# A change to a kernel

A Trainium2 kernel in Tile for eight cores. Each change is traced through the code before it is run; then its result is given, and at the end why.

## The inputs

From the reference program:

~~~python
kernel_name = 'mk_audio_tower_d1_tok_audfeat768_r4_790319'
~~~

The reference program's inputs, by name, type and shape, before any split over the cores:

~~~text
x: bfloat16 [64, 125, 192]
L0_tok_W_w: bfloat16 [192, 192]
L0_tok_W_b: bfloat16 [192]
L0_tok_b: bfloat16 [192]
L0_tok_V_w: bfloat16 [1, 192]
L0_tok_V_b: bfloat16 [1]
L0_tok_P_w: bfloat16 [192, 192]
L0_tok_P_b: bfloat16 [192]
L0_attn_w_q: bfloat16 [8, 192, 96]
L0_attn_w_k: bfloat16 [8, 192, 96]
L0_attn_w_v: bfloat16 [8, 192, 96]
L0_attn_w_o: bfloat16 [8, 96, 192]
L0_attn_rel_emb: bfloat16 [8, 199, 96, 1]
L0_ffn_gate_weight: bfloat16 [8, 192]
L0_ffn_gate_bias: bfloat16 [8]
L0_ffn_w1: bfloat16 [8, 128, 192]
L0_ffn_w2: bfloat16 [8, 192, 128]
L0_ffn_w3: bfloat16 [8, 128, 192]
L0_ffn_sw1: bfloat16 [128, 192]
L0_ffn_sw2: bfloat16 [192, 128]
L0_ffn_sw3: bfloat16 [128, 192]
~~~

## The kernel

This version passes the check below.

~~~python
import concourse.bass as bass
from concourse import mybir
from contextlib import ExitStack
BF = mybir.dt.bfloat16
F32 = mybir.dt.float32
HF = mybir.dt.float16
A = mybir.ActivationFunctionType
OP = mybir.AluOpType
X = mybir.AxisListType.X
NB = 8
S = 125
D = 192
H = 8
DH = 96
NP = 61
E = 8
T = NB * NP
HT = T // 2
SCALE = DH ** -0.5
AXES = ("core_a", "core_b", "hbm")
def input_shard_spec():
    spec = {"x": (AXES, None, None)}
    for n in ("L0_attn_w_q", "L0_attn_w_k", "L0_attn_w_v", "L0_attn_w_o", "L0_ffn_w1", "L0_ffn_w2", "L0_ffn_w3"):
        spec[n] = (AXES, None, None)
    return spec
def kernel(tc, ins, outs):
    nc = tc.nc
    V, S_, G, PE = nc.vector, nc.scalar, nc.gpsimd, nc.tensor
    group = [list(range(8))]
    ET = mybir.EngineType
    with ExitStack() as ctx:
        cst = ctx.enter_context(tc.tile_pool(name="cst", bufs=1))
        wrk = ctx.enter_context(tc.tile_pool(name="wrk", bufs=2))
        psp = ctx.enter_context(tc.tile_pool(name="psp", bufs=7, space=bass.MemoryType.PSUM))
        psa = ctx.enter_context(tc.tile_pool(name="psa", bufs=1, space=bass.MemoryType.PSUM))
        drm = ctx.enter_context(tc.tile_pool(name="drm", bufs=1, space=bass.MemoryType.DRAM))
        ctx.enter_context(tc.manual_schedule(engines={ET.PE, ET.Activation, ET.DVE, ET.Pool}))
        def mm():
            return psp.tile([128, 512], F32, name="mm")
        def tp(dt=BF):
            return psp.tile([128, 1024], dt, name="tp", tag="mm")
        def sb(shape, dt, name):
            return cst.tile(shape, dt, name=name)
        xr = sb([125, 2, 4, D], BF, "xr")
        xs = ins["x"].rearrange("b s d -> (b s) d").rearrange("(hf r j) d -> hf r j d", hf=2, j=4)
        wW = sb([96, 2, D], BF, "wW")
        rows = sb([8, D], BF, "rows")
        brow = sb([3, D], BF, "brow")
        w3_ = sb([96, 3, 2, DH], BF, "w3_")
        wo = sb([96, D], BF, "wo")
        wP = sb([96, 2, D], BF, "wP")
        w13 = sb([128, 2, 2, D], BF, "w13")
        w2 = sb([96, 2, 2, 128], BF, "w2")
        rel = sb([128, H, DH], BF, "rel")
        gb = sb([128, E], BF, "gb")
        nc.sync.dma_start(out=xr[0:112, 0], in_=xs[0, 0:112])
        nc.scalar.dma_start(out=xr[112:125, 0], in_=xs[0, 112:125])
        nc.sync.dma_start(out=xr[0:112, 1], in_=xs[1, 0:112])
        nc.sync.dma_start(out=brow[0:1, :], in_=ins["L0_tok_W_b"][None, :])
        nc.sync.dma_start(out=brow[1:2, :], in_=ins["L0_tok_b"][None, :])
        nc.sync.dma_start(out=brow[2:3, :], in_=ins["L0_tok_V_w"][:, :])
        nc.scalar.dma_start(out=wW[:], in_=ins["L0_tok_W_w"].rearrange("(c p) t -> p c t", c=2))
        tiny = sb([1, 2], F32, "tiny")
        V.memset(tiny[:], 0.0)
        S_.activation(tiny[:], tiny[:], A.Tanh)
        nc.scalar.dma_start(out=rel[:], in_=ins["L0_attn_rel_emb"][:, 36:164, :, :].rearrange("h r d o -> r h (d o)"))
        for i, n in enumerate(("L0_attn_w_q", "L0_attn_w_k", "L0_attn_w_v")):
            nc.sync.dma_start(out=w3_[:, i], in_=ins[n][0].rearrange("(c p) d -> p c d", c=2))
        nc.sync.dma_start(out=wo[:], in_=ins["L0_attn_w_o"][0])
        def moe_loads(k, eng):
            n = ("L0_ffn_w1", "L0_ffn_w3", "L0_ffn_w2") if k == 0 else ("L0_ffn_sw1", "L0_ffn_sw3", "L0_ffn_sw2")
            a, b, c = (ins[i][0] if k == 0 else ins[i][:, :] for i in n)
            eng.dma_start(out=w13[:, k, 0], in_=a)
            eng.dma_start(out=w13[:, k, 1], in_=b)
            eng.dma_start(out=w2[:, k], in_=c.rearrange("(c p) i -> p c i", c=2))
        moe_loads(0, nc.sync)
        nc.sync.dma_start(out=rows[:], in_=ins["L0_ffn_gate_weight"][:, :])
        ident = sb([128, 128], BF, "ident")
        idh = sb([128, 128], HF, "idh")
        maskT = sb([128, S], BF, "maskT")
        mhalf = sb([128, 4], F32, "mhalf")
        xTB = sb([128, 1000], BF, "xTB")
        PTB = sb([128, D], BF, "PTB")
        WTB = sb([128, D], BF, "WTB")
        xP = sb([S, NB, 194], HF, "xP")
        xPl = sb([S, NB, D], HF, "xPl")
        V.memset(ident[:], 0.0)
        wz = sb([128, 512], BF, "wz")
        V.memset(wz[:], 0.0)
        V.memset(WTB[64:128, :], 0.0)
        V.memset(PTB[64:128, :], 0.0)
        V.memset(maskT[:], 0.0)
        V.memset(xTB[64:128, :], 0.0)
        V.memset(xTB[64:65, :], 1.0)
        V.memset(mhalf[:], -0.5)
        V.memset(xP[:, :, 192:194], 1.0)
        G.dma_start(out=xr[112:125, 1], in_=xs[1, 112:125])
        G.dma_start(out=wP[:], in_=ins["L0_tok_P_w"].rearrange("(c p) t -> p c t", c=2))
        G.dma_start(out=PTB[64:65, :], in_=ins["L0_tok_P_b"][None, :])
        G.affine_select(out=ident[:], in_=ident[:], compare_op=OP.not_equal, fill=1.0, base=0,
                        pattern=[[-1, 128]], channel_multiplier=1)
        for q in (0, 64):
            m = maskT[q:q + 64, :]
            G.affine_select(out=m, in_=m, compare_op=OP.is_ge, fill=-1e30, base=0, pattern=[[1, S]], channel_multiplier=-2)
            G.affine_select(out=m, in_=m, compare_op=OP.is_ge, fill=-1e30, base=3, pattern=[[-1, S]], channel_multiplier=2)
        G.dma_start(out=gb[:], in_=ins["L0_ffn_gate_bias"][None, :].to_broadcast([128, E]))
        tA = sb([128, T], HF, "tA")
        tE = sb([128, T], HF, "tE")
        tO = sb([128, T], HF, "tO")
        t2A = sb([128, T], HF, "t2A")
        t2E = sb([128, T], HF, "t2E")
        t2O = sb([128, T], HF, "t2O")
        brev = sb([128, H, NP], HF, "brev")
        sel = sb([128, 128], BF, "sel")
        perm = sb([128, 2, 2, 122], HF, "perm")
        tri = sb([128, E, E], F32, "tri")
        gb2 = sb([128, E], F32, "gb2")
        Pm = [sb([128, H, 64], HF, f"Pm{i}") for i in range(4)]
        def pool_consts_a():
            G.memset(tE[64:128, :], 0.0)
            G.memset(tO[0:64, :], 0.0)
            G.memset(brev[:], 0.0)
            G.memset(sel[:], 0.0)
            for o in (0, 64):
                G.affine_select(out=sel[:, o:o + 61], in_=sel[:, o:o + 61], compare_op=OP.not_equal, fill=1.0,
                                base=-60, pattern=[[1, 61]], channel_multiplier=1)
            for q in Pm:
                G.memset(q[:, :, 61:64], 0.0)
        def pool_consts_b():
            G.memset(t2E[64:128, :], 0.0)
            G.memset(t2O[0:64, :], 0.0)
            G.memset(perm[:], 0.0)
            for i in range(2):
                v = perm[i * 64:i * 64 + 61]
                G.affine_select(out=v, in_=v, compare_op=OP.not_equal, fill=1.0, base=i * 61,
                                pattern=[[122, 2], [-1, 2], [-2, 122]], channel_multiplier=1)
            G.tensor_tensor(gb2[:], gb[:], gb[:], OP.add)
            G.memset(tri[:], 1.0)
            G.affine_select(out=tri[:], in_=tri[:], compare_op=OP.is_gt, fill=0.0, base=0,
                            pattern=[[1, E], [-1, E]], channel_multiplier=0)
        pool_consts_a()
        moe_loads(1, nc.gpsimd)
        def fill(n):
            w = psa.tile([128, 512], F32, name="warm", tag="acc")
            for i in range(n):
                PE.matmul(w[:], wz[:, 0:128], wz[:], start=True, stop=True)
        fill(6)
        smT = sb([128, 2, 8], BF, "smT")
        bias = sb([128, 2], F32, "bias")
        WTA = sb([128, D], BF, "WTA")
        PTA = sb([128, D], BF, "PTA")
        xTA = sb([128, 1000], BF, "xTA")
        def wtrans(src, tA_, tB_):
            t = tp()
            for c in range(2):
                PE.transpose(t[:, c * 96:c * 96 + 96], src[:, c, 0:128], ident[0:96, 0:96])
            for c in range(2):
                PE.transpose(t[0:64, 192 + c * 96:288 + c * 96], src[:, c, 128:192], ident[0:96, 0:96])
            V.tensor_copy(tA_[:], t[:, 0:192])
            V.tensor_copy(tB_[0:64, :], t[0:64, 192:384])
        def rtrans(src, n):
            t = tp()
            PE.transpose(t[:, 0:n], src[0:n, 0:128], ident[0:n, 0:n])
            PE.transpose(t[0:64, 16:16 + n], src[0:n, 128:192], ident[0:n, 0:n])
            PE.transpose(t[64:128, 16:16 + n], src[0:n, 128:192], ident[0:n, 0:n])
            return t
        for hf in range(2):
            ta = tp()
            tb = tp()
            cs_ = slice(hf * 500, hf * 500 + 500)
            for j in range(4):
                PE.transpose(ta[:, j * 126:j * 126 + S], xr[:, hf, j, 0:128], ident[0:S, 0:S])
            for j in range(4):
                PE.transpose(tb[0:64, j * 126:j * 126 + S], xr[:, hf, j, 128:192], ident[0:S, 0:S])
            V.tensor_copy(xTA[:, cs_].rearrange("p (r j) -> p j r", j=4),
                          ta[:, 0:504].rearrange("p (j r) -> p j r", j=4)[:, :, 0:S])
            dst, src = (xTB[0:64, cs_].rearrange("p (r j) -> p j r", j=4),
                        tb[0:64, 0:504].rearrange("p (j r) -> p j r", j=4)[:, :, 0:S])
            S_.copy(dst, src)
            if hf == 0:
                wtrans(wW, WTA, WTB)
        vrep = sb([128, 2, 64], BF, "vrep")
        t = rtrans(brow, 3)
        tv_ = t[:, 0:32].rearrange("p (a b) -> p a b", a=2)
        V.tensor_reduce(bias[:], tv_[:, :, 0:2], X, OP.add)
        V.tensor_copy(vrep[:], tv_[:, :, 2:3].to_broadcast([128, 2, 64]))
        def xproj(b2):
            p = mm()
            for i in range(2):
                c = slice((b2 * 2 + i) * S, (b2 * 2 + i) * S + S)
                PE.matmul(p[0:S, i * D:(i + 1) * D], xTA[:, c], PTA[:], start=True, stop=False)
                PE.matmul(p[0:S, i * D:(i + 1) * D], xTB[:, c], PTB[:], start=False, stop=True)
            bs, pv = slice(b2 * 2, b2 * 2 + 2), p[0:S, 0:2 * D].rearrange("p (a d) -> p a d", a=2)
            S_.copy(xP[:, bs, 0:192], pv)
            los[b2] = pv
        los = {}
        def xproj_lo(b2):
            bs = slice(b2 * 2, b2 * 2 + 2)
            V.tensor_tensor(xPl[:, bs, :], los[b2], xP[:, bs, 0:192], OP.subtract)
        ATA = sb([128, 1000], HF, "ATA")
        ATB = sb([128, 2, 250], HF, "ATB")
        def at(hf):
            cs_ = slice(hf * 500, hf * 500 + 500)
            p = mm()
            PE.matmul(p[:, 0:500], WTA[:, 0:128], xTA[:, cs_], start=True, stop=False)
            PE.matmul(p[:, 0:500], WTB[:, 0:128], xTB[:, cs_], start=False, stop=True)
            S_.activation(ATA[:, cs_], p[:, 0:500], A.Tanh, bias=bias[:, 0:1])
        def atB(hf):
            pB = mm()
            for w, xx, st in ((WTA, xTA, True), (WTB, xTB, False)):
                for i in range(2):
                    c = hf * 500 + i * 250
                    PE.matmul(pB[i * 64:i * 64 + 64, 0:250], w[:, 128:192], xx[:, c:c + 250], start=st, stop=not st)
            return pB
        def atB_act(hf, pB):
            S_.activation(ATB[:, hf, :], pB[:, 0:250], A.Tanh, bias=bias[:, 1:2])
        mineA = sb([128, 576], HF, "mineA")
        mineE = sb([128, 576], BF, "mineE")
        shW = sb([128, 576], BF, "shW")
        qkv = sb([96, 3, D], BF, "qkv")
        attnW = sb([128, H, 576], HF, "attnW")
        moeW = sb([128, E, 576], BF, "moeW")
        cc1 = tc.collective(replica_groups=group, shared_outs=[attnW[:], moeW[:]], sems=2)
        cc = cc1.__enter__()
        def headw():
            p = mm()
            PE.matmul(p[:, 0:192], qkv[:, 1, 0:128], qkv[:, 0, :], start=True, stop=True)
            PE.matmul(p[:, 192:384], qkv[:, 2, 0:128], wo[:], start=True, stop=True)
            p2 = mm()
            PE.matmul(p2[0:64, 0:192], qkv[:, 1, 128:192], qkv[:, 0, :], start=True, stop=True)
            PE.matmul(p2[64:128, 0:192], qkv[:, 2, 128:192], wo[:], start=True, stop=True)
            S_.copy(mineA[:, 0:384], p[:, 0:384])
            S_.copy(mineA[:, 384:576], p2[:, 0:192])
            i1 = cc.remote_dma_broadcast_einops(attnW[:], mineA[:], remote_sem=cc.sems[0], repeat="R p f -> S p R f")
            return i1
        def expw(k):
            t = tp()
            for i in range(2):
                PE.transpose(t[:, i * 128:i * 128 + 128], w13[:, k, i, 0:128], ident[:])
                PE.transpose(t[:, 384 + i * 96:480 + i * 96], w2[:, k, i, :], ident[0:96, 0:96])
            for i in range(2):
                PE.transpose(t[i * 64:i * 64 + 64, 256:384], w13[:, k, i, 128:192], ident[:])
            return t
        eb = sb([S, 2, 2, 128], HF, "eb")
        ebT = sb([128, 2, 2, S], HF, "ebT")
        bands = {}
        def band_mm(hf):
            pl = mm()
            bands[hf] = pl
            PE.matmul(pl[:, 0:250], ident[:], maskT[:, None, :].to_broadcast([128, 2, S]), start=True, stop=False)
            for i in range(2):
                c = hf * 500 + i * 250
                PE.matmul(pl[i * 64:i * 64 + 64, 0:250], vrep[:, 0, :], ATA[:, c:c + 250], start=False, stop=False)
            for i in range(2):
                r = slice(i * 64, i * 64 + 64)
                PE.matmul(pl[r, 0:250], vrep[r, 1, :], ATB[r, hf, :], start=False, stop=True)
        def band_max(hf):
            nm = wrk.tile([128, 2], F32, name="nm")
            V.tensor_reduce(nm[:], bands[hf][:, 0:250].rearrange("p (b t) -> p b t", b=2), X, OP.max, negate=True)
            return nm
        def band_ex(hf, nm):
            for j in range(2):
                S_.activation(ebT[:, hf, j, :], bands[hf][:, j * S:j * S + S], A.Exp, bias=nm[:, j:j + 1])
        def band2(hf):
            t = tp(HF)
            for j in range(2):
                PE.transpose(t[0:S, j * 128:j * 128 + 128], ebT[:, hf, j, :], idh[:])
            V.tensor_copy(eb[:, hf].rearrange("p j q -> p (j q)"), t[0:S, 0:256])
        def stats(src, n):
            st = wrk.tile([128, 6], F32, name="st", bufs=4)
            V.bn_stats(st[0:n], src)
            return st
        def layernorm(srcs, dsts, n, sts=None):
            mv = wrk.tile([128, 2, 2], F32, name="mv")
            sts = sts or [stats(srcs[g], n) for g in range(2)]
            for g in range(2):
                V.bn_aggr(mv[0:n, g, :], sts[g][0:n])
            ve = wrk.tile([128, 2], F32, name="ve")
            V.tensor_scalar(ve[0:n], mv[0:n, :, 1], 1e-5, None, OP.add)
            rs = wrk.tile([128, 2], F32, name="rs")
            G.tensor_tensor(rs[0:n], ve[0:n], mhalf[0:n, 0:2], OP.pow)
            yield
            for g in range(2):
                V.tensor_scalar(dsts[g], srcs[g], mv[0:n, g, 0:1], rs[0:n, g:g + 1], OP.subtract, OP.mult)
        h = sb([128, 4, D], F32, "h")
        hh = sb([128, 4, D], HF, "hh")
        hl = sb([128, 4, D], HF, "hl")
        xn = sb([128, 4, D], HF, "xn")
        u = sb([128, 12, T], HF, "u")
        Y = sb([128, 12, T], HF, "Y")
        h2 = sb([122, 4, D], F32, "h2")
        x2 = sb([122, 4, D], HF, "x2")
        def run(gen):
            for _ in gen:
                pass
        def tokens(f):
            gs_ = (2 * f, 2 * f + 1)
            ps, sts = [], []
            de = wrk.tile([128, 2], F32, name="de")
            rd = wrk.tile([128, 2], F32, name="rd")
            mv = wrk.tile([128, 2, 2], F32, name="mv1")
            for g in gs_:
                p = mm()
                for i in range(2):
                    b = g * 2 + i
                    w = eb[:, b // 4, b % 2, b % 4 // 2 * 64:b % 4 // 2 * 64 + 64]
                    PE.matmul(p[i * 64:i * 64 + 64, 0:193], w, xP[:, b, 0:193], start=True, stop=False)
                    PE.matmul(p[i * 64:i * 64 + 64, 0:192], w, xPl[:, b, :], start=False, stop=True)
                ps.append(p)
            yield
            for k in range(2):
                sts.append(stats(ps[k][:, 0:192], 128))
                V.tensor_copy(de[:, k:k + 1], ps[k][:, 192:193])
            for k in range(2):
                V.bn_aggr(mv[:, k, :], sts[k][:])
            ve = wrk.tile([128, 2], F32, name="ve1")
            V.scalar_tensor_tensor(ve[:], de[:], 1e-5, de[:], OP.mult, OP.mult)
            V.tensor_tensor(ve[:], ve[:], mv[:, :, 1], OP.add)
            rs = wrk.tile([128, 2], F32, name="rs1")
            G.tensor_tensor(rs[:], ve[:], mhalf[:, 0:2], OP.pow)
            V.reciprocal(rd[:], de[:])
            yield
            for k, g in enumerate(gs_):
                V.tensor_scalar(xn[:, g, :], ps[k][:, 0:192], mv[:, k, 0:1], rs[:, k:k + 1], OP.subtract, OP.mult)
            yield
            t = tp(HF)
            for k in range(2):
                g = 2 * f + k
                PE.transpose(t[:, k * 128:k * 128 + 128], xn[:, g, 0:128], idh[:])
            for k in range(2):
                g = 2 * f + k
                PE.transpose(t[0:64, 256 + k * 128:384 + k * 128], xn[:, g, 128:192], idh[:])
                PE.transpose(t[64:128, 256 + k * 128:384 + k * 128], xn[:, g, 128:192], idh[:])
            fs = slice(f * HT, f * HT + HT)
            tv = t[:, 0:512].rearrange("p (c b q) -> p c b q", c=2, b=4)
            V.tensor_copy(tA[:, fs].rearrange("p (b q) -> p b q", b=4), tv[:, 0, :, 0:61])
            V.tensor_copy(tE[0:64, fs].rearrange("p (b q) -> p b q", b=4), tv[0:64, 1, :, 0:61])
            V.tensor_copy(tO[64:128, fs].rearrange("p (b q) -> p b q", b=4), tv[64:128, 1, :, 0:61])
            for k, g in enumerate(gs_):
                S_.activation(h[:, g, :], ps[k][:, 0:192], A.Identity, scale=rd[:, k:k + 1])
        def hsplit(f):
            ff = slice(2 * f, 2 * f + 2)
            G.tensor_copy(hh[:, ff, :], h[:, ff, :])
            G.tensor_tensor(hl[:, ff, :], h[:, ff, :], hh[:, ff, :], OP.subtract)
        es = sb([128, H], F32, "es")
        esb = sb([128, H], HF, "esb")
        def posbias0(a, b):
            V.tensor_reduce(es[:, a:b], rel[:, a:b, :], X, OP.add)
            if b == H:
                V.tensor_scalar(esb[:], es[:], 1.0 / SCALE, None, OP.mult)
        def posbias1():
            t = tp(HF)
            PE.transpose(t[0:8, 0:128], esb[:], idh[:])
            est = sb([8, 128], HF, "est")
            S_.copy(est[:], t[0:8, 0:128])
            esd = drm.tile([8, 128], HF, name="esd")
            nc.sync.dma_start(out=esd[:], in_=est[:])
            base = esd[:, :]
            for i0, n in ((0, 48), (48, 13)):
                src = bass.AP(tensor=base.tensor, offset=base.offset + i0 + 3, ap=[[1, n], [128, H], [1, NP]])
                nc.sync.dma_start(out=brev[i0:i0 + n], in_=src)
        at(0)
        atB_act(0, atB(0))
        posbias0(0, 4)
        wtrans(wP, PTA, PTB)
        V.tensor_copy(idh[:], ident[:])
        at(1)
        posbias0(4, 8)
        band_mm(0)
        nm0 = band_max(0)
        band_ex(0, nm0)
        t = tp()
        for i in range(3):
            for c in range(2):
                PE.transpose(t[0:96, i * D + c * 96:i * D + c * 96 + 96], w3_[:, i, c, :], ident[0:96, 0:96])
        V.tensor_copy(qkv[:].rearrange("p a b -> p (a b)"), t[0:96, 0:576])
        xproj(0)
        xproj(1)
        pB1 = atB(1)
        band2(0)
        xproj_lo(0)
        xproj_lo(1)
        inc1 = headw()
        atB_act(1, pB1)
        t0, t1 = tokens(0), tokens(1)
        next(t0)
        xproj(2)
        xproj(3)
        band_mm(1)
        next(t0)
        te = [expw(0), expw(1)]
        S_.copy(mineE[:], te[0][:, 0:576])
        fill(1)
        next(t0)
        nm1 = band_max(1)
        band_ex(1, nm1)
        run(t0)
        posbias1()
        S_.copy(shW[:], te[1][:, 0:576])
        cc.wait_inc(cc.sems[0], inc1, acquire=[attnW[:]])
        VB = sb([128, 4, D], HF, "VB")
        aw = attnW[:].rearrange("p (a two) f -> p two a f", two=2)
        nc.sync.dma_start(out=VB[0:64], in_=aw[64:128, 0, :, 384:576])
        nc.sync.dma_start(out=VB[64:128], in_=aw[64:128, 1, :, 384:576])
        def uproj(f, jj, eng):
            fs = slice(f * HT, f * HT + HT)
            p = mm()
            for k in range(2):
                j = jj * 2 + k
                o = p[:, k * HT:k * HT + HT]
                if j < 8:
                    PE.matmul(o, attnW[:, j, 0:128], tA[:, fs], start=True, stop=False)
                    PE.matmul(o, attnW[:, j, 384:512], tE[:, fs], start=False, stop=True)
                else:
                    for c, (ws, tt) in enumerate((((128, 192), tA), ((512, 576), tE))):
                        for i in range(2):
                            hd = (j - 8) * 2 + i
                            PE.matmul(p[i * 64:i * 64 + 64, k * HT:k * HT + HT], attnW[:, hd, ws[0]:ws[1]], tt[:, fs],
                                      start=(c == 0), stop=(c == 1))
            ov, iv = u[:, jj * 2:jj * 2 + 2, fs], p[:, 0:T].rearrange("p (a t) -> p a t", a=2)
            if eng is None:
                V.tensor_copy(ov[:, 0], iv[:, 0])
                S_.copy(ov[:, 1], iv[:, 1])
            elif eng is V:
                V.tensor_copy(ov, iv)
            else:
                S_.copy(ov, iv)
        def sprod(g):
            p = mm()
            pv = p[:, 0:488]
            PE.matmul(pv, sel[:], brev[:].rearrange("p h k -> p (h k)"), start=True, stop=False)
            cbs = [slice((g * 2 + i) * 61, (g * 2 + i) * 61 + 61) for i in range(2)]
            for i in range(2):
                PE.matmul(p[i * 64:i * 64 + 61, 0:488], tA[:, cbs[i]], u[:, 0:8, cbs[i]], start=False, stop=False)
            for par, tt in ((0, tE), (1, tO)):
                for i in range(2):
                    ph = p[i * 64:i * 64 + 61, 0:488].rearrange("p (a two k) -> p two a k", two=2, k=61)
                    PE.matmul(ph[:, par], tt[:, cbs[i]], u[:, 8:12, cbs[i]], start=False, stop=(par == 1))
            return p
        def softmax(g, p):
            p3 = p[:, 0:488].rearrange("p (h k) -> p h k", h=H)
            mx = wrk.tile([128, H], BF, name="mx")
            V.tensor_reduce(mx[:], p3, X, OP.max, negate=True)
            return mx
        def expo(p, mx):
            PE.matmul(p[:, 0:488], ident[:], mx[:, :, None].to_broadcast([128, H, NP]), start=False, stop=True, skip_group_check=True)
            ex = wrk.tile([128, H, NP], HF, name="ex")
            S_.activation(ex[:], p[:, 0:488].rearrange("p (h k) -> p h k", h=H), A.Exp, scale=SCALE)
            return ex
        def softmax2(g, ex, eng=G):
            den = wrk.tile([128, H], F32, name="den")
            V.tensor_reduce(den[:], ex[:], X, OP.add)
            V.reciprocal(den[:], den[:])
            eng.tensor_tensor(Pm[g][:, :, 0:61], ex[:], den[:, :, None].to_broadcast([128, H, NP]), OP.mult)
        PTs = {}
        def ptrans(g):
            Pg = Pm[g]
            t = tp(HF)
            for hd in range(H):
                for i in range(2):
                    r = slice(i * 64, i * 64 + 64)
                    PE.transpose(t[r, hd * 64:hd * 64 + 64], Pg[r, hd, :], idh[r, r])
            PT = wrk.tile([128, H, 64], HF, name="PT")
            V.tensor_copy(PT[:].rearrange("p h q -> p (h q)"), t[:, 0:512])
            PTs[g] = PT
        def ypart(g):
            PT = PTs[g]
            pAs, pBs = [mm() for _ in range(2)], [mm() for _ in range(2)]
            rs = [slice(i * 64, i * 64 + 64) for i in range(2)]
            cbs = [slice((g * 2 + i) * 61, (g * 2 + i) * 61 + 61) for i in range(2)]
            for i in range(2):
                PE.matmul(pAs[i][:, 0:488], xn[rs[i], g, 0:128], PT[rs[i], :, 0:61], start=True, stop=True)
            for i in range(2):
                PTv = PT[rs[i]].rearrange("p (a two) q -> p two a q", two=2)
                for par in range(2):
                    PE.matmul(pBs[i][par * 64:par * 64 + 64, 0:HT], xn[rs[i], g, 128:192], PTv[:, par, :, 0:61],
                              start=True, stop=True)
            return pAs, pBs, cbs
        def yevA(y, sides=(0, 1)):
            for i in sides:
                S_.copy(Y[:, 0:8, y[2][i]], y[0][i][:, 0:488].rearrange("p (h q) -> p h q", h=8))
        def yevB(y, sides=(0, 1)):
            for i in sides:
                V.tensor_copy(Y[:, 8:12, y[2][i]], y[1][i][:, 0:HT].rearrange("p (h q) -> p h q", h=4))
        cwbs, cwhs, h2st = {}, {}, {}
        def oproj(f, cut):
            for tau in range(2):
                k = 2 * f + tau
                p = mm()
                o = p[0:122, 0:192]
                for gl in range(2):
                    for i, part in enumerate((hh, hl)):
                        PE.matmul(o, perm[:, gl, tau, :], part[:, 2 * f + gl, :], start=(gl + i == 0), stop=False)
                tok = slice(f * HT + tau, f * HT + HT, 2)
                for j in range(12):
                    rhs = attnW[:, j, 192:384] if j < 8 else VB[:, j - 8, :]
                    PE.matmul(o, Y[:, j, tok], rhs, start=False, stop=(j == 11))
                    if j == cut:
                        yield
                yield
                h2st[k] = stats(o, 122)
                S_.copy(h2[:, k, :], o)
                yield
        def norm2(f):
            yield from layernorm([h2[:, 2 * f + k, :] for k in range(2)], [x2[:, 2 * f + k, :] for k in range(2)], 122,
                                 [h2st[2 * f + k] for k in range(2)])
            yield
            fs = slice(f * HT, f * HT + HT)
            t = tp(HF)
            for k in range(2):
                g = 2 * f + k
                PE.transpose(t[:, k * 122:k * 122 + 122], x2[:, g, 0:128], idh[0:122, 0:122])
            for k in range(2):
                g = 2 * f + k
                PE.transpose(t[0:64, 256 + k * 122:378 + k * 122], x2[:, g, 128:192], idh[0:122, 0:122])
                PE.transpose(t[64:128, 256 + k * 122:378 + k * 122], x2[:, g, 128:192], idh[0:122, 0:122])
            V.tensor_copy(t2A[:, fs], t[:, 0:HT])
            V.tensor_copy(t2E[0:64, fs], t[0:64, 256:256 + HT])
            V.tensor_copy(t2O[64:128, fs], t[64:128, 256:256 + HT])
            yield
        def route(f, eng):
            pg = mm()
            for k in range(2):
                c = slice(f * HT + k * 122, f * HT + k * 122 + 122)
                PE.matmul(pg[0:122, k * 8:k * 8 + 8], t2A[:, c], smT[:, 0, 0:8], start=True, stop=False)
                PE.matmul(pg[0:122, k * 8:k * 8 + 8], t2E[:, c], smT[:, 1, 0:8], start=False, stop=True)
            cw = wrk.tile([122, 2, E + 1], F32, name="cw")
            G.memset(cw[:, :, E:E + 1], 1e-6)
            th = wrk.tile([122, 2, E], F32, name="th")
            S_.activation(th[:].rearrange("p g e -> p (g e)"), pg[0:122, 0:16], A.Tanh, scale=0.5)
            yield
            sv = wrk.tile([122, 2, E], F32, name="sv")
            V.tensor_tensor(sv[:], th[:], gb2[0:122, None, :].to_broadcast([122, 2, E]), OP.add)
            yield
            gs = wrk.tile([122, 2, 4], F32, name="gs")
            s2_ = sv[:].rearrange("p g (a two) -> p g a two", two=2)
            V.tensor_tensor(gs[:], s2_[:, :, :, 0], s2_[:, :, :, 1], OP.add)
            def pair(v, n):
                return v[:, :, None, :].to_broadcast([122, 2, n, n]), v[:, :, :, None].to_broadcast([122, 2, n, n])
            eq8 = wrk.tile([122, 2, E, E], F32, name="eq8")
            gt8 = wrk.tile([122, 2, E, E], F32, name="gt8")
            bt4 = wrk.tile([122, 2, 4, 8], F32, name="bt4")
            V.tensor_tensor(eq8[:], *pair(sv, E), OP.is_equal)
            yield
            V.tensor_tensor(bt4[:, :, :, 4:8], *pair(gs, 4), OP.is_equal)
            V.tensor_tensor(bt4[:, :, :, 0:4], *pair(gs, 4), OP.is_gt)
            yield
            V.tensor_tensor(bt4[:, :, :, 4:8], bt4[:, :, :, 4:8], tri[0:122, None, 0:4, 0:4].to_broadcast([122, 2, 4, 4]), OP.mult)
            V.tensor_tensor(gt8[:], *pair(sv, E), OP.is_gt)
            yield
            rk4 = wrk.tile([122, 2, 4], F32, name="rk4")
            V.tensor_reduce(rk4[:], bt4[:], X, OP.add)
            V.tensor_tensor(eq8[:], eq8[:], tri[0:122, None, :, :].to_broadcast([122, 2, E, E]), OP.mult)
            yield
            gon = wrk.tile([122, 2, E], F32, name="gon")
            V.tensor_scalar(gon[:].rearrange("p g (a two) -> p g a two", two=2), rk4[:, :, :, None].to_broadcast([122, 2, 4, 2]),
                            1.5, None, OP.is_lt)
            V.tensor_tensor(gt8[:], gt8[:], eq8[:], OP.add)
            yield
            sc = wrk.tile([122, 2, E], F32, name="sc")
            V.tensor_scalar(sc[:], th[:], 0.5, 0.5, OP.mult, OP.add)
            V.tensor_tensor(gt8[:], gt8[:], gon[:, :, None, :].to_broadcast([122, 2, E, E]), OP.mult)
            yield
            V.tensor_tensor(sc[:], sc[:], gon[:], OP.mult)
            rk8 = wrk.tile([122, 2, E], F32, name="rk8")
            V.tensor_reduce(rk8[:], gt8[:], X, OP.add)
            yield
            V.scalar_tensor_tensor(cw[:, :, 0:E], rk8[:], 1.5, sc[:], OP.is_lt, OP.mult)
            yield
            cs = wrk.tile([122, 2], F32, name="cs")
            V.tensor_reduce(cs[:], cw[:], X, OP.add)
            yield
            V.reciprocal(cs[:], cs[:])
            yield
            cwh = wrk.tile([122, 2, E], HF, name="cwh")
            V.tensor_tensor(cwh[:], cw[:, :, 0:E], cs[:, :, None].to_broadcast([122, 2, E]), OP.mult)
            cwhs[f] = cwh
        def spread(f, e0):
            if f not in cwbs:
                cwbs[f] = wrk.tile([128, E, HT], HF, name="cwb")
            p = mm()
            for k in range(2):
                for tau in range(2):
                    c0 = k * HT + tau * 122
                    PE.matmul(p[:, c0:c0 + 122], cwhs[f][:, tau, e0 + k:e0 + k + 1].to_broadcast([122, 128]),
                              idh[0:122, 0:122], start=True, stop=True)
            S_.copy(cwbs[f][:, e0:e0 + 2, :], p[:, 0:T].rearrange("p (a t) -> p a t", a=2))
        outv = outs[0].rearrange("b p d -> (b p) d").rearrange("(r f s t) d -> f s r (t d)", r=8, f=2, t=2)
        every = [sb([122, 8, 2 * D], BF, f"every{f}") for f in range(2)]
        def moe(f, grp):
            fs = slice(f * HT, f * HT + HT)
            accf = psa.tile([128, 512], F32, name="accf", tag="acc")
            acc = accf[0:122, 0:384].rearrange("p (a d) -> p a d", a=2)
            def first(es_):
                p1, p3 = mm(), mm()
                for k, e in enumerate(es_):
                    w = shW if e < 0 else moeW[:, e]
                    o1 = p1[:, k * HT:k * HT + HT]
                    o3 = p3[:, k * HT:k * HT + HT]
                    PE.matmul(o1, w[:, 0:128], t2A[:, fs], start=True, stop=False)
                    PE.matmul(o1, w[:, 256:384], t2E[:, fs], start=False, stop=True)
                    PE.matmul(o3, w[:, 128:256], t2A[:, fs], start=True, stop=False)
                    PE.matmul(o3, w[:, 256:384], t2O[:, fs], start=False, stop=True)
                n = len(es_)
                sl = wrk.tile([128, 2, HT], HF, name="sl", bufs=3)
                S_.activation(sl[:, 0:n], p1[:, 0:n * HT].rearrange("p (a t) -> p a t", a=n), A.Silu)
                return sl, p3
            def mid(es_, sl, p3, eng):
                n = len(es_)
                if es_[0] >= 0 and eng is not None:
                    sl2 = wrk.tile([128, 2, HT], HF, name="sl2", bufs=3)
                    eng.tensor_tensor(sl2[:, 0:n], sl[:, 0:n], cwbs[f][:, es_[0]:es_[0] + n, :], OP.mult)
                    sl = sl2
                ue = wrk.tile([128, 2, HT], HF, name="ue", bufs=3)
                if eng is None:
                    pc = wrk.tile([128, 2, HT], HF, name="pc")
                    V.tensor_tensor(pc[:, 0:n], p3[:, 0:n * HT].rearrange("p (a t) -> p a t", a=n), cwbs[f][:, es_[0]:es_[0] + n, :], OP.mult)
                    V.tensor_tensor(ue[:, 0:n], sl[:, 0:n], pc[:, 0:n], OP.mult)
                    return ue
                V.tensor_tensor(ue[:, 0:n], sl[:, 0:n], p3[:, 0:n * HT].rearrange("p (a t) -> p a t", a=n), OP.mult)
                return ue
            def last(es_, ue):
                for k, e in enumerate(es_):
                    w = shW if e < 0 else moeW[:, e]
                    for tau in range(2):
                        PE.matmul(acc[:, tau, :], ue[:, k, tau * 122:tau * 122 + 122], w[:, 384:576],
                                  start=(e == grp[0][0] and tau == 0), stop=(e == grp[-1][-1]), skip_group_check=True)
            st = {}
            def fin():
                o = sb([122, 2, D], BF, f"o{f}")
                V.tensor_tensor(o[:], acc[:], h2[:, 2 * f:2 * f + 2, :], OP.add)
                return o
            def do(what, i, eng=V):
                if what == "first":
                    st[i] = first(grp[i])
                elif what == "mid":
                    st[i] = mid(grp[i], *st[i], eng)
                else:
                    last(grp[i], st[i])
            return do, fin
        def step(gen):
            try:
                next(gen)
                return None
            except StopIteration as s:
                return (s.value,)
        def steps(gen, n):
            for _ in range(n):
                if step(gen) is not None:
                    break
        uproj(0, 0, S_)
        band2(1)
        uproj(0, 1, S_)
        xproj_lo(2)
        xproj_lo(3)
        t = rtrans(rows, 8)
        uproj(0, 2, S_)
        next(t1)
        next(t1)
        V.tensor_copy(smT[:], t[:, 0:32].rearrange("p (a b) -> p a b", a=2)[:, :, 0:8])
        uproj(0, 3, V)
        next(t1)
        uproj(0, 4, S_)
        uproj(0, 5, S_)
        run(t1)
        hsplit(0)
        inc2 = cc.remote_dma_broadcast_einops(moeW[:], mineE[:], remote_sem=cc.sems[1], repeat="R p f -> S p R f")
        cc.wait_inc(cc.sems[1], inc2, acquire=[moeW[:]])
        cc1.__exit__(None, None, None)
        s0 = sprod(0)
        s1 = sprod(1)
        sm0 = softmax(0, s0)
        ex0 = expo(s0, sm0)
        uproj(1, 0, S_)
        sm1 = softmax(1, s1)
        ex1 = expo(s1, sm1)
        softmax2(0, ex0)
        uproj(1, 4, S_)
        softmax2(1, ex1)
        pool_consts_b()
        hsplit(1)
        uproj(1, 1, V)
        uproj(1, 5, S_)
        ptrans(0)
        uproj(1, 2, S_)
        y0 = ypart(0)
        yevA(y0)
        ptrans(1)
        yevB(y0)
        uproj(1, 3, S_)
        y1 = ypart(1)
        s2 = sprod(2)
        yevA(y1)
        yevB(y1)
        sm2 = softmax(2, s2)
        s3 = sprod(3)
        ex2 = expo(s2, sm2)
        sm3 = softmax(3, s3)
        op0 = oproj(0, 3)
        next(op0)
        ex3 = expo(s3, sm3)
        S_.activation(tiny[:], tiny[:], A.Silu)
        softmax2(2, ex2)
        next(op0)
        softmax2(3, ex3, V)
        next(op0)
        next(op0)
        ptrans(2)
        run(op0)
        n0 = norm2(0)
        next(n0)
        y2 = ypart(2)
        yevA(y2)
        ptrans(3)
        next(n0)
        fill(2)
        y3 = ypart(3)
        yevA(y3)
        yevB(y2)
        run(n0)
        yevB(y3)
        op1 = oproj(1, 7)
        next(op1)
        r0 = route(0, V)
        next(r0)
        next(op1)
        steps(r0, 3)
        next(op1)
        next(op1)
        next(op1)
        pairs = [[0, 1], [2, 3], [4, 5], [6, 7]]
        m0, fin0 = moe(0, [[-1]] + pairs)
        m0("first", 0)
        m0("first", 1)
        m0("first", 2)
        steps(r0, 6)
        next(op1)
        steps(r0, 20)
        run(op1)
        n1 = norm2(1)
        next(n1)
        m0("mid", 0)
        spread(0, 0)
        m0("last", 0)
        spread(0, 2)
        next(n1)
        m0("mid", 1)
        spread(0, 4)
        run(n1)
        m0("first", 3)
        m0("mid", 2, G)
        r1 = route(1, V)
        next(r1)
        m0("last", 1)
        steps(r1, 4)
        spread(0, 6)
        m0("first", 4)
        m0("last", 2)
        m0("mid", 3, G)
        steps(r1, 5)
        m1, fin1 = moe(1, pairs + [[-1]])
        m1("first", 0)
        m0("last", 3)
        steps(r1, 20)
        m0("mid", 4, G)
        m1("first", 1)
        spread(1, 0)
        spread(1, 2)
        m0("last", 4)
        o0 = fin0()
        cc2 = tc.collective(replica_groups=group, shared_outs=[every[0][:], every[1][:]], sems=5)
        cc = cc2.__enter__()
        def send(f, o, parts, slots):
            return [cc.remote_dma_broadcast_einops(every[f][a:b], o[a:b].rearrange("p t d -> p (t d)"),
                                                   remote_sem=cc.sems[s], repeat="R p f -> S p R f")
                    for (a, b), s in zip(parts, slots)]
        def receive(f, parts, slots, incs):
            for (a, b), s, inc in zip(parts, slots, incs):
                cc.wait_inc(cc.sems[s], inc, acquire=[every[f][a:b]])
                while a < b:
                    n = (b - a) // 16 * 16 or b - a
                    nc.sync.dma_start(out=outv[f, a:a + n], in_=every[f][a:a + n])
                    a += n
        c0 = (((0, 64), (64, 122)), (0, 1))
        receive(0, *c0, send(0, o0, *c0))
        m1("mid", 0)
        m1("first", 2)
        spread(1, 4)
        spread(1, 6)
        m1("mid", 1, G)
        m1("last", 0)
        m1("first", 3)
        m1("last", 1)
        m1("mid", 2)
        m1("first", 4)
        m1("last", 2)
        m1("mid", 3, None)
        m1("mid", 4)
        m1("last", 3)
        m1("last", 4)
        o1 = fin1()
        c1 = (((0, 48), (48, 96), (96, 122)), (2, 3, 4))
        receive(1, *c1, send(1, o1, *c1))
        cc2.__exit__(None, None, None)
~~~

## The check

Each version is built for the chip and then run in the instruction-level simulator with its race detector on. The run must end, and the outputs must be finite and agree with the reference within bounds. A version can fail by a data race, a semaphore race, a deadlock, NaN or inf, wrong values, a read of memory that it has not written, or a refusal by the build. The simulator fills memory that was never written with NaN and refuses most reads of bytes that still belong to an earlier tile. Tile gives a tile its slot at its first write; tiles of one tag take their slots in the order in which the code first writes them, while other ready work may be reordered; a deadlock over slots is found when the kernel is built.

## Change 1, to the kernel above

~~~diff
--- before.py
+++ after.py
@@ -390,13 +390,14 @@
         next(t0)
         te = [expw(0), expw(1)]
         S_.copy(mineE[:], te[0][:, 0:576])
-        fill(1)
+        xproj_lo(2)
         next(t0)
+        xproj_lo(3)
+        S_.copy(shW[:], te[1][:, 0:576])
+        run(t0)
+        posbias1()
         nm1 = band_max(1)
         band_ex(1, nm1)
-        run(t0)
-        posbias1()
-        S_.copy(shW[:], te[1][:, 0:576])
         cc.wait_inc(cc.sems[0], inc1, acquire=[attnW[:]])
         VB = sb([128, 4, D], HF, "VB")
         aw = attnW[:].rearrange("p (a two) f -> p two a f", two=2)
@@ -649,14 +650,12 @@
                 if step(gen) is not None:
                     break
         uproj(0, 0, S_)
+        uproj(0, 1, S_)
         band2(1)
-        uproj(0, 1, S_)
-        xproj_lo(2)
-        xproj_lo(3)
-        t = rtrans(rows, 8)
         uproj(0, 2, S_)
         next(t1)
         next(t1)
+        t = rtrans(rows, 8)
         V.tensor_copy(smT[:], t[:, 0:32].rearrange("p (a b) -> p a b", a=2)[:, :, 0:8])
         uproj(0, 3, V)
         next(t1)
~~~

### Trace

1. Hunks.
 - Hunk 1 removes `fill(1)` (psa tag "acc"). It brings `xproj_lo(2)` and `xproj_lo(3)` (V, `los` PSUM tiles, `xPl`) up around `next(t0)`. It moves `S_.copy(shW[:], te[1]...)`, `run(t0)` and `posbias1()` ahead of `band_max(1)`/`band_ex(1)`.
 - Hunk 2 swaps `uproj(0, 1, S_)` with `band2(1)`, drops the old `xproj_lo` calls, and moves `t = rtrans(rows, 8)` after two `next(t1)`. Psp tag "mm", 7 slots.

2. Slots at `te = [expw(0), expw(1)]`. Live tiles are the two `p` of `tokens(0)`, `los[2]`, `los[3]`, `bands[1]`, te[0] and te[1], which makes 7. Are 7 available? The headw tiles end with `S_.copy(mineA...)`, pB1 ends at `atB_act(1, pB1)`, and los 0 and 1 end at `xproj_lo(0)` and `xproj_lo(1)`. All of these stand earlier in program order. The count is exactly 7 and the diff does not touch it.

3. Next request: the transposes' `t = tp(HF)` inside `run(t0)`. In the new order `S_.copy(mineE[:], te[0]...)` frees one slot, `xproj_lo(2)` another, `xproj_lo(3)` a third, and the shW copy a fourth. Does any of these readers wait on the new `t`? Each reads a tile whose PE writes came earlier. V runs lo(2), the two xn `tensor_scalar`, lo(3), then the tA/tE/tO copies. S runs mineE, shW, then the h activations. So there is no cycle. `posbias1` takes one more slot with only p0, p1, bands[1] and `t` live.

4. `bands[1]` now lives longer, until `band_ex(1, nm1)`, after `posbias1()`. Between them PE asks only for the two tiles of step 3. `band_max` needs only the PE writes of `band_mm(1)`, issued long before. S reaches `band_ex` after the `est` copy, whose transpose needs `esb`, made by `posbias0(4, 8)`. Nothing there needs `ebT[:, 1]`, so the chain ends.

5. Does `xproj_lo(2)` have its operands? `los[b2] = pv` and `S_.copy(xP[:, bs, 0:192], pv)` both run in `xproj(2)`, called before `band_mm(1)`. lo(3) likewise from `xproj(3)`. Operands are one PSUM, one SBUF, with an SBUF output: the Trainium skill allows VectorE one PSUM tensor input.

6. Does the early write disturb `tokens(0)`? Its matmuls read `xPl[:, b, :]` for b = 0..3. lo(2) writes b = 4,5 and lo(3) writes b = 6,7, so the regions are disjoint. `tokens(1)` reads b = 4..7 at the first `next(t1)`, in hunk 2, after the writes. RAW is tracked by Tile.

7. Order of `band2(1)`. It reads `ebT[:, 1]` for j = 0,1, both written by `band_ex(1)` in hunk 1. It writes `eb[:, 1]`, read by `tokens(1)` with `b // 4` = 1. After the swap it still precedes `next(t1)`. `uproj(0, 1, S_)` reads attnW, tA and tE, all ready after `run(t0)` and `wait_inc`, and touches neither eb nor ebT.

8. `rtrans(rows, 8)` after two `next(t1)`. Is `t` stale when smT reads it? The assignment is the line directly before `V.tensor_copy(smT[:], t[:, 0:32]...)`. The read columns 0:8 and 16:24 on all 128 partitions are written by the three transposes (0:8 full, 16:24 in both halves). PE needs a slot: p of g = 2 and 3 are live, and the uproj(0,2) tile is freed by its S copy, so four or more are spare. smT is first read in `route`, later.

9. Wrk rings. "nm" gets its second tile of two. "st" has 4 slots for two tiles of t0 and two of t1. "de", "rd" and "mv1" are first written in the same t0, t1 order. No new tile appears and none is written in a changed order within its tag.

10. Removed `fill(1)`. Its `warm` tile is never read, its data come from the zeroed `wz`, and it carries no explicit wait. `fill(2)` and the accf tiles still follow on the same tag. The loss is PE activity only.

11. Collectives. `cc.wait_inc(cc.sems[0], inc1, ...)` stays after `posbias1`. The inc2 send stays after the `mineE` copy. shW is local, written once and read in `first`. No semaphore value changes.

12. Weighing: every moved reader still follows its writer, and PSUM pressure falls after the seven-tile peak. The riskiest access is `xproj_lo(2)` reading `los[2]` early. It is closed by `los[b2] = pv` in the earlier `xproj(2)`. Forecast: the version should pass.

Verdict before the run: it passes the check (chance of passing: 95 in 100).

### Result

The version passed the check.

## Why change 1 passed

A near version read memory that it had not written, or went out of bounds:

~~~text
concourse.bass_interp.WorkerFailure: Worker process crashed during simulation: 1 (exit code 1), 2 (exit code 1), 3 (exit code 1), 4 (exit code 1), 5 (exit code 1), 6 (exit code 1), 7 (exit code 1), 8 (exit code 1)
Worker 1 raised RuntimeError: Attempt to read data for sbuf tensor eb_271 (id: 57) accessed memory that's uninitialized
(The other workers' errors are in this exception's `raised`, and on stderr.)
~~~

From that version to this one:

~~~diff
--- before.py
+++ after.py
@@ -652,9 +652,9 @@
         uproj(0, 0, S_)
         uproj(0, 1, S_)
+        band2(1)
+        uproj(0, 2, S_)
+        next(t1)
+        next(t1)
         t = rtrans(rows, 8)
-        next(t1)
-        uproj(0, 2, S_)
-        band2(1)
-        next(t1)
         V.tensor_copy(smT[:], t[:, 0:32].rearrange("p (a b) -> p a b", a=2)[:, :, 0:8])
         uproj(0, 3, V)
~~~

The easiest place to break was the position of `band2(1)` in the reordered block. The first `next(t1)` makes `tokens(1)` issue matmuls for b = 4 to 7. Their weights are `eb[:, b // 4, ...]`, that is `eb[:, 1]`. The only writer of that half is the `V.tensor_copy(eb[:, hf]...)` inside `band2(1)`. In this version `band2(1)` stands after `uproj(0, 1, S_)` and before the first `next(t1)`, so the copy is issued before the read and Tile orders the pair.

The near version had `next(t1)`, `uproj(0, 2, S_)`, `band2(1)`, `next(t1)`. There the matmuls came before any write of `eb[:, 1]`, so there was no write for Tile to order them after. Its message, a read of uninitialized `eb_271`, names that tensor. The message does not name the instruction, but only `tokens` reads `eb`, and `band2(0)` had already written the half that `tokens(0)` reads, so the readers are the matmuls of `tokens(1)`.

The deciding rule is in the code and in how Tile works: it orders a read behind a write that the program issues earlier, so the program must issue the producer first. The source of `band2(1)` is safe too: `band_ex(1, nm1)` writes both j halves of `ebT[:, 1]` well before.

On a chip. No chip run of this version is shown, and a pass in the simulator leaves that open.

The trace in hindsight. Step 7 decided it: "it still precedes `next(t1)`" names the pair that the near version broke. Recounted: seven live tiles at the `te` line, b = 4 to 7 for `tokens(1)`, and smT columns 0:8 and 16:24. Step 7's "all ready after `run(t0)` and `wait_inc`" rests on the `acquire=[attnW[:]]` dependency: the call itself holds no engine, and the later reads of attnW wait for the count. Step 12 ranked `los[2]` as the riskiest access, while the near run shows the `eb` read was closer to failing. The pass settles the seven-slot doubt of steps 2 and 3, since a deadlock over slots is found when the kernel is built.

To carry over. When a generator's `next()` calls are reordered with other blocks, list what each segment reads and check that the call that writes it, here `band2(1)` for `eb[:, 1]`, still comes earlier in the program.
